# A change to a kernel

A Trainium2 kernel in raw Bass. Each change is traced through the code before it is run; then its result is given, and at the end why.

## The inputs

From the reference program:

~~~python
kernel_name = 'mk_flamingo_gated_d2_seqx_r8_8bfa4c'
~~~

The reference program's inputs, by name, type and shape:

~~~text
x: float32 [4, 256, 256]
ctx_512: float32 [4, 256, 64]
g_xattn: float32 [2]
g_ffn: float32 [2]
L0_xattn_W_k: float32 [64, 64]
L0_xattn_b_k: float32 [64]
L0_xattn_ln_gamma: float32 [256]
L0_xattn_ln_beta: float32 [256]
L0_ffn_gate_w: float32 [1024, 256]
L0_ffn_gate_b: float32 [1024]
L0_ffn_val_w: float32 [1024, 256]
L0_ffn_val_b: float32 [1024]
L0_ffn_out_w: float32 [256, 1024]
L0_ffn_out_b: float32 [256]
L1_xattn_Wq: float32 [2048, 256]
L1_xattn_w_kc_q: float32 [16, 128, 192]
L1_xattn_w_kc_kv: float32 [16, 128, 64]
L1_xattn_W_qr: float32 [16, 192, 64]
L1_xattn_W_kr: float32 [16, 64, 64]
L1_xattn_Wo: float32 [256, 2048]
L1_ffn_gating_w: float32 [256, 8]
L1_ffn_w1: float32 [8, 256, 1024]
L1_ffn_b1: float32 [8, 1024]
L1_ffn_w2: float32 [8, 1024, 256]
L1_ffn_b2: float32 [8, 256]
~~~

## The kernel

This version passes the check below. Parts that the changes do not touch are left out, as marked.

~~~python
from contextlib import ExitStack
import numpy as np
import concourse.bass as bass
from concourse import mybir
ALU = mybir.AluOpType
ACT = mybir.ActivationFunctionType
AX = mybir.AxisListType
F32 = mybir.dt.float32
F16 = mybir.dt.float16
BF16 = mybir.dt.bfloat16
U32 = mybir.dt.uint32
P = 128
B, S, D = 4, 256, 256
T = B * S
NT = T // P
TPB = S // P
KC = D // P
DC = 64
FH = 4 * D
# ... lines 20 to 32 left out
WS = 64.0
# ... lines 34 to 36 left out
def program(nc, A, out):
    ctx = ExitStack()
    with ctx:
        def sb(name, shape, dt=F32):
            return ctx.enter_context(nc.sbuf_tensor(name, shape, dt))
        def sem(name):
            return ctx.enter_context(nc.semaphore(name))
# ... lines 44 to 59 left out
        bank = [psum[:, 512 * i:512 * i + 512] for i in range(8)]
# ... lines 61 to 63 left out
        identf = sb("identf", [P, P])
        ident16 = sb("ident16", [P, P], F16)
        identb = sb("identb", [P, P], BF16)
        neg16 = sb("neg16", [P, P], F16)
        onesf = sb("onesf", [P, P])
        ctx_n = sb("ctx_n", [P, NT, DC])
# ... lines 70 to 91 left out
        kvt = [kvT0[:, i * T // 2:(i + 1) * T // 2].bitcast(F16) for i in range(2)]
        kv0_f = lp([NT * DC])
        kv0 = kv0_f.rearrange("p (a b) -> p a b", a=NT)
        kvr = [kv0_f[:, i * NT * DC // 2:(i + 1) * NT * DC // 2].bitcast(F16).rearrange("p (a b) -> p a b", a=NT)
# ... lines 96 to 106 left out
        kvdup = w0([NT * 2, DC]).rearrange("p (t j) d -> p t j d", t=NT)
        w0([6 * 256])
        outT = w0([2, S])
# ... lines 110 to 138 left out
        kcos = sb("kcos", [P, TPB, DC])
        ksin = sb("ksin", [P, TPB, DC])
# ... lines 141 to 149 left out
        wraw = [r1[:, 2048 * i:2048 * (i + 1)] for i in range(3)]
# ... lines 151 to 156 left out
        wabs = sb("wabs", [P, 3])
        gw = sb("gw", [P, 3])
# ... lines 159 to 191 left out
        gwt = sb("gwt", [P, KC, NE])
# ... lines 193 to 217 left out
        side = sb("side", [P, 1])
        ws = sb("ws", [P, NT])
        wn = sb("wn", [P, NT, TOPK])
# ... lines 221 to 228 stand in the diff
        c_dve, c_pool, c_act = sem("c_dve"), sem("c_pool"), sem("c_act")
        s_init = sem("s_init")
        v_st, g_rs = [sem(f"v_st{i}") for i in range(4)], [sem(f"g_rs{i}") for i in range(4)]
        v_u0, v_u1, v_u2, v_ob, g_xb = sem("v_u0"), sem("v_u1"), sem("v_u2"), sem("v_ob"), sem("g_xb")
        s_tanh = sem("s_tanh")
        p_kvT, a_kvT, p_kv, v_kv = sem("p_kvT"), sem("a_kvT"), sem("p_kv"), sem("v_kv")
        v_y0, p_yT0, a_yT0, p_oT, a_oT = sem("v_y0"), sem("p_yT0"), sem("a_yT0"), sem("p_oT"), sem("a_oT")
        p_sim, v_sst, g_srs, v_z, g_z, v_nm0, a_exp0 = (sem("p_sim"), sem("v_sst"), sem("g_srs"), sem("v_z"),
                                                       sem("g_z"), sem("v_nm0"), sem("a_exp0"))
        a_abs, p_abs, v_tern = sem("a_abs"), sem("p_abs"), sem("v_tern")
        v_q, p_qT, a_qT, p_gv, v_gv, a_silu = sem("v_q"), sem("p_qT"), sem("a_qT"), sem("p_gv"), sem("v_gv"), sem("a_silu")
        g_u, v_hq, p_hT, a_hT, p_fo = sem("g_u"), sem("v_hq"), sem("p_hT"), sem("a_hT"), sem("p_fo")
        v_qs2, a_rnd = sem("v_qs2"), sem("a_rnd")
        a_neg, p_set, a_hi, p_lo, a_lo, p_ks, a_ks = (sem("a_neg"), sem("p_set"), sem("a_hi"), sem("p_lo"), sem("a_lo"),
                                                     sem("p_ks"), sem("a_ks"))
        v_y2, p_yT2, a_yT2, v_yT2 = sem("v_y2"), sem("p_yT2"), sem("a_yT2"), sem("v_yT2")
        v_kr, p_kr, a_kr, v_krl = sem("v_kr"), sem("p_kr"), sem("a_kr"), sem("v_krl")
        p_qb, v_t1, v_t2, g_rope = sem("p_qb"), sem("v_t1"), sem("v_t2"), sem("g_rope")
        p_qz, a_qz, v_qz = sem("p_qz"), sem("a_qz"), sem("v_qz")
        p_sc, v_max, a_exp, p_at, a_at, v_at, p_cx = (sem("p_sc"), sem("v_max"), sem("a_exp"), sem("p_at"),
                                                     sem("a_at"), sem("v_at"), sem("p_cx"))
        v_norm, p_ct, a_ct, v_ct, p_out = sem("v_norm"), sem("p_ct"), sem("a_ct"), sem("v_ct"), sem("p_out")
        v_y3, g_row, p_yT3, a_yT3, p_lg = sem("v_y3"), sem("g_row"), sem("p_yT3"), sem("a_yT3"), sem("p_lg")
        v_el, a_el, v_oh, p_pos, v_idx, v_meta = sem("v_el"), sem("a_el"), sem("v_oh"), sem("p_pos"), sem("v_idx"), sem("v_meta")
        a_we, v_we = sem("a_we"), sem("v_we")
# ... lines 254 to 260 stand in the diff
        def unit(u):
            bk = bank[6 + u % 2]
            if u >= 3 * NG:
                return bk[:, 0:D], [n[:, u - 3 * NG, :] for n in nn]
            g, r = u // 3, u % 3
            if r < KC:
                return (bk.rearrange("p (a b) -> p a b", a=2),
                        [m[:, r, :, g * G * HALF:g * G * HALF + 2 * P] for m in m1])
# ... lines 269 to 275 stand in the diff
            g, h = n // G, n % G
            return [c for c in {2: [QT * (g + 2)], 3: [QT * (g + 2) + 1, QT * (g + 2) + 2]}.get(h, []) if c < QT * NGB]
# ... lines 278 to 283 left out
        block = ctx.enter_context(nc.Block())
        @block.sync
# ... lines 286 to 299 stand in the diff
                sp.dma_start(kcq[:, hs16, :], A["w_kc_q"].rearrange("h k n -> k h n")[:, hs16, :]).then_inc(d_m[i], 16)
            for dst, name in ((gb_b, "gate_b"), (vb_b, "val_b"), (ob_b, "out_b")):
                sp.dma_start(dst, A[name].partition_broadcast(P)).then_inc(d_gb, 16)
            sp.dma_start(woT, A["WoT"].rearrange("(h k) n -> k h n", k=P)).then_inc(d_n, 16)
            sp.dma_start(kckv, A["w_kc_kv"].rearrange("h k n -> k h n")).then_inc(d_n, 16)
            sp.wait_ge(v_tern, 3)
            sp.wait_ge(a_abs, 3)
            sp.dma_start(zl, A["ZL"].rearrange("a k n -> k a n")).then_inc(d_z, 16)
            sp.dma_start(zr, A["ZR"].rearrange("a k n -> k a n")).then_inc(d_z, 16)
            for i in range(SLOTS // (2 * CAP)):
                sp.dma_start(buf_d[2 * CAP * i:2 * CAP * (i + 1), :], A["empty"]).then_inc(d_zero, 16)
            sp.wait_ge(p_set, 3 * NG)
            sp.dma_start(cosq, A["cosq"]).then_inc(d_t, 16)
            sp.dma_start(sinq, A["sinq"]).then_inc(d_t, 16)
            sp.wait_ge(p_set, KB)
            sp.wait_ge(v_u1, NT)
            sp.wait_ge(p_ks, 2 * NG)
            sp.dma_start(b2b, A["b2"].partition_broadcast(P)).then_inc(d_b, 16)
            for j in range(2):
                sp.dma_start(b2c[j * W3:(j + 1) * W3], A["b2"][:, j * P:(j + 1) * P].partition_broadcast(W3)).then_inc(d_b, 16)
            def weights(e):
                if e >= 1:
                    sp.wait_ge(v_we, 4 * e)
                sp.dma_start(eraw[:, 0, :].rearrange("p (a b) -> p a b", a=KC),
                             A["w1"][e].rearrange("(a p) n -> p a n", p=P)).then_inc(d_e, 16)
                sp.dma_start(eraw[:, 1, :].rearrange("p (a b) -> p a b", a=MH),
                             A["w2"][e].rearrange("(a p) n -> p a n", p=P)).then_inc(d_e, 16)
            def dispatched(e):
                if e == 0:
                    sp.wait_ge(d_scat, 16 * NT * TOPK)
                elif e >= 2:
                    sp.wait_ge(p_bT, 2 * (e - 1))
                    sp.wait_ge(v_meta, e - 1)
                sp.dma_start(slots_u[:, e % 2, 0:2, :], buf_d[e * CAP:e * CAP + 2 * P, :].rearrange("(a p) c -> p a c", p=P))\
                    .then_inc(d_slot[e % 2], 16)
                sp.dma_start(slots_u[0:W3, e % 2, 2, :], buf_d[e * CAP + 2 * P:(e + 1) * CAP, :]).then_inc(d_slot[e % 2], 16)
# ... lines 336 to 339 left out
            for b in range(B):
                sp.wait_ge(v_u2, b + 1)
# ... lines 342 to 344 left out
                sp.dma_start(out_v[:, pair_of(b), :], x_sb[:, pair_of(b), :]).then_inc(d_out, 16)
# ... lines 346 to 349 left out
            sp.wait_ge(d_out, 16 * B)
            for r in range(6):
                sp.wait_ge(d_add[r], 16 * NE // 2)
        @block.gpsimd
        def _(pool):
            chain = [0]
            def link(ins):
                chain[0] += 1
                ins.then_inc(c_pool, 1)
                pool.wait_ge(c_pool, chain[0])
            nc.gpsimd.memset(onesf[:, :], 1.0).then_inc(s_init, 1)
            nc.gpsimd.memset(onesb[:, :], 1.0).then_inc(s_init, 1)
            nc.gpsimd.memset(mhalf[:, :], -0.5).then_inc(s_init, 1)
            nc.gpsimd.memset(magic[:, :], MAGIC).then_inc(s_init, 1)
            pool.wait_ge(s_init, 4)
# ... lines 365 to 367 left out
            def std(k, b):
                pool.wait_ge(v_st[k], b + 1)
                inv_std(TPB * b, TPB * b + TPB, g_rs[k], mv, vareps, rstd, 1e-5)
# ... lines 371 to 373 left out
            def scale_shift(b):
                pool.wait_ge(v_z, b + 1)
                if b == 0:
                    pool.wait_ge(d_l, 64)
# ... lines 378 to 381 left out
            def add_out_bias(b):
                pool.wait_ge(v_ob, 1)
                pool.wait_ge(v_q, TPB * (b + 1))
                xs = x_sb[:, TPB * b:TPB * b + TPB, :]
                nc.gpsimd.tensor_tensor(xs, xs, ob_b.unsqueeze(1).broadcast_to([P, TPB, D]), ALU.add).then_inc(g_xb, 1)
            for b in range(B):
                std(0, b)
            for s in range(B):
# ... lines 390 to 400 stand in the diff
                nc.gpsimd.tensor_tensor(v_sb[:, t % 2, UD:FH], v_sb[:, t % 2, UD:FH], g_sb[:, t % 2, UD:FH], ALU.mult)\
# ... lines 402 to 413 stand in the diff
                pool.wait_ge(v_t1, c + 1)
                if c >= QT:
# ... lines 416 to 418 left out
            def route_rows(b):
                for t in (TPB * b, TPB * b + 1):
                    pool.wait_ge(v_y3, t + 1)
                    link(nc.gpsimd.tensor_copy(rows[:, t, 0:D], y_sb[:, t, :]))
# ... lines 423 to 464 left out
            for e in range(NE):
                for m in range(MH):
                    n = e * MH + m
                    pool.wait_ge(v_h, n + 1)
                    nc.gpsimd.tensor_tensor(hs[1][:, m, :], hr[:, n % 2, :], hs[0][:, m, :], ALU.subtract)\
# ... lines 470 to 475 left out
        @block.scalar
        def _(act):
# ... lines 478 to 495 stand in the diff
            act.dma_start(iota8[:, :], A["iota8"]).then_inc(d_c, 16)
            act.dma_start(spare[:, :], A["spare"]).then_inc(d_c, 16)
            act.dma_start(tokid[:, :], A["tokid"]).then_inc(d_c, 16)
            act.dma_start(side[:, :], A["side"]).then_inc(d_c, 16)
            act.wait_ge(s_init, 4)
            act.wait_ge(d_g, 32)
            A_(tgx[:, :], gx[:, :], ACT.Tanh).then_inc(s_tanh, 1)
            A_(tgf[:, :], gf[:, :], ACT.Tanh).then_inc(s_tanh, 1)
            act.wait_ge(d_l, 64)
            for i in range(2):
                act.wait_ge(p_kvT, i + 1)
                A_(kvT0[0:DC, 512 * i:512 * i + 512], bank[i][0:DC, :], ACT.Identity, bias=bkc[0:DC, :])\
                    .then_inc(a_kvT, 1)
            def rows_turned(b):
                act.wait_ge(p_yT0, b + 1)
                A_(yt_f[:, :, b * S:(b + 1) * S], bank[4 + b % 2].rearrange("p (a b) -> p a b", a=KC), ACT.Copy)\
                    .then_inc(a_yT0, 1)
            def out_turned(b):
                act.wait_ge(p_oT, b + 1)
                if b >= 2:
# ... lines 516 to 522 stand in the diff
                act.wait_ge(v_nm0, b + 1)
                for t in (TPB * b, TPB * b + 1):
                    A_(y_sb[:, t, :], y_sb[:, t, :], ACT.Exp, bias=nm0[:, t:t + 1], accum_out=sum0[:, t:t + 1])\
                        .then_inc(a_exp0, 1)
            def unit_high(u):
                act.wait_ge(p_set, u + 1)
                src, dst = unit(u)
                A_(dst[0], src, ACT.Copy, scale=WS).then_inc(a_hi, 1)
            def unit_low(u):
                act.wait_ge(p_lo, u + 1)
                src, dst = unit(u)
                A_(dst[1], src, ACT.Copy, scale=WS).then_inc(a_lo, 1)
            for s in range(B + 1):
                if s < B:
# ... lines 537 to 562 stand in the diff
            def q_turned(t):
                act.wait_ge(p_qT, t + 1)
                if t >= 2:
                    act.wait_ge(p_gv, 2 * t - 2)
                A_(qT[:, t % 2, :], bank[0][:, 0:P].bitcast(BF16), ACT.Copy).then_inc(a_qT, 1)
            def yth_of(b):
                act.wait_ge(p_yT2, b + 1)
                A_(yth[:, :, b * S:(b + 1) * S], bank[Y2_BANK[b]].rearrange("p (a b) -> p a b", a=KC), ACT.Copy)\
                    .then_inc(a_yT2, 1)
            for s in range(NT + 2):
                if s == 0:
                    q_turned(0)
                if s + 1 < NT:
# ... lines 576 to 583 stand in the diff
                if s >= 2:
                    act.wait_ge(p_hT, s - 1)
                    A_(hqT[:, s % 2, :], bank[5][:, :].bitcast(BF16), ACT.Copy).then_inc(a_hT, 1)
                for u in units_at(s)[1:]:
                    unit_high(u)
# ... lines 589 to 603 stand in the diff
                if g >= 2:
                    act.wait_ge(p_sc, G * (g - 1))
                A_(qz[0][:, g % 2, :].rearrange("p (a b) -> p a b", a=2), qz_ps, ACT.Copy).then_inc(a_qz, 1)
# ... lines 607 to 616 left out
            def at_high(n):
# ... lines 618 to 620 left out
                A_(at[0][:, n % 2, :], bank[5][:, :], ACT.Copy).then_inc(a_at, 1)
            def ct_high(g):
# ... lines 623 to 625 left out
                A_(ct[0], bank[2][:, :], ACT.Copy).then_inc(a_ct, 1)
            def split_high(k):
# ... lines 628 to 631 left out
                A_(we[q // 2][0][:, e % 2, (q % 2) * EH:(q % 2 + 1) * EH],
                   eraw[:, q // 2, (q % 2) * EH:(q % 2 + 1) * EH], ACT.Copy, scale=WS).then_inc(a_we, 1)
            def route_turned(b):
# ... lines 635 to 637 left out
                A_(yt4, bank[0][:, :].rearrange("p (a b) -> p a b", a=KC), ACT.Copy).then_inc(a_yT3, 1)
            def route_exp(b):
                act.wait_ge(v_el, b + 1)
                A_(el[:, pair_of(b), :], el[:, pair_of(b), :], ACT.Exp).then_inc(a_el, 1)
# ... lines 642 to 662 left out
            def rows_high(e):
# ... lines 664 to 666 left out
                A_(bufT[:, 0, :], bank[0][:, :].bitcast(F16)[:, 0:KC * CAP], ACT.Copy).then_inc(a_bT, 1)
            rows_high(0)
            for e in range(NE):
                for m in range(MH):
# ... lines 671 to 674 left out
                    A_(hs[0][:, m, :], bank[2 + n % 3][:, 0:CAP], ACT.Relu, bias=b1w[:, n:n + 1]).then_inc(a_h, 1)
# ... lines 676 to 680 left out
        def _(dve):
            V = nc.vector
            chain = [0]
            def link(ins):
                chain[0] += 1
                ins.then_inc(c_dve, 1)
                dve.wait_ge(c_dve, chain[0])
            def normed(t, sig):
                V.tensor_scalar(y_sb[:, t, :], x_sb[:, t, :], mv[:, t, 0:1], rstd[:, t:t + 1],
                                ALU.subtract, ALU.mult).then_inc(sig, 1)
# ... lines 691 to 701 left out
            for h in range(2):
                dve.wait_ge(d_x[h], 16)
# ... lines 704 to 708 left out
            dve.wait_ge(d_l, 64)
            V.tensor_tensor(kv0, bank[2][:, :].rearrange("p (a b) -> p a b", a=NT),
# ... lines 711 to 717 stand in the diff
                    ins = V.tensor_tensor(ya[:, b, :, DC // 2:DC], xr[:, b, :, 0:DC // 2], ksin[:, :, DC // 2:DC],
                                          ALU.mult)
                link(ins)
            def context_rotated():
                for b in range(B):
                    ins = V.tensor_tensor(xr[:, b], xr[:, b], kcos[:, :, :], ALU.mult)
                link(ins)
                link(V.tensor_tensor(ctx_n[:, :, :], ctx_n[:, :, :], yb.rearrange("p (t d) -> p t d", t=NT), ALU.add))
                for j in range(2):
# ... lines 727 to 733 stand in the diff
                dst = (gtern, vtern, otern)[i].rearrange("p a b -> p (a b)")
                link(V.tensor_scalar(dst, wraw[i], nthr[:, i:i + 1], None, ALU.is_lt))
            def above(i):
                dst = (gtern, vtern, otern)[i].rearrange("p a b -> p (a b)")
# ... lines 738 to 744 stand in the diff
                for i in range(TPB):
                    ins = V.bn_aggr(mv2[:, TPB * b + i, :], stats2[:, TPB * b + i, :])
# ... lines 747 to 753 stand in the diff
                                          ALU.subtract, ALU.mult)
                ins.then_inc(v_z, 1)
            def sim_max(b):
                dve.wait_ge(g_z, b + 1)
                ts = slice(TPB * b, TPB * b + TPB)
                V.tensor_reduce(nm0[:, ts], y_sb[:, ts, :], AX.X, ALU.max, negate=True).then_inc(v_nm0, 1)
            def sim_update(b):
                dve.wait_ge(a_exp0, TPB * (b + 1))
                if b == 0:
                    dve.wait_ge(s_tanh, 2)
                ts = slice(TPB * b, TPB * b + TPB)
                link(V.reciprocal(r0[:, ts], sum0[:, ts]))
                link(V.tensor_scalar(r0[:, ts], r0[:, ts], tgx[:, 0:1], None, ALU.mult))
                for t in (TPB * b, TPB * b + 1):
                    V.scalar_tensor_tensor(x_sb[:, t, :], y_sb[:, t, :], r0[:, t:t + 1], x_sb[:, t, :],
                                           ALU.mult, ALU.add).then_inc(v_u0, 1)
            def q_stats(b):
                dve.wait_ge(v_u0, TPB * (b + 1))
                stats_of(b, v_st[1])
            def q_rows(b):
                ts = slice(TPB * b, TPB * b + TPB)
                dve.wait_ge(g_rs[1], b + 1)
                for t in (TPB * b, TPB * b + 1):
                    ins = V.tensor_scalar(y_sb[:, t, :], x_sb[:, t, :], mv[:, t, 0:1], rstd[:, t:t + 1],
                                          ALU.subtract, ALU.mult)
                link(ins)
                link(V.tensor_reduce(am[:, ts], y_sb[:, ts, :], AX.X, ALU.max, apply_absolute_value=True))
                link(V.tensor_scalar(am[:, ts], am[:, ts], 1e-5, 1 / 127.0, ALU.max, ALU.mult))
                link(V.reciprocal(qs[:, ts], am[:, ts]))
                V.tensor_scalar(sgs[:, ts], am[:, ts], gw[:, 0:1], None, ALU.mult)
                V.tensor_scalar(svs[:, ts], am[:, ts], gw[:, 1:2], None, ALU.mult)
                for t in (TPB * b, TPB * b + 1):
                    ins = V.tensor_scalar(y_sb[:, t, :], y_sb[:, t, :], qs[:, t:t + 1], MAGIC, ALU.mult, ALU.add)
# ... lines 787 to 818 stand in the diff
            V.tensor_scalar(ob_b, ob_b, tgf[:, 0:1], None, ALU.mult).then_inc(v_ob, 1)
            def evict(s, dst, first, scale, bias):
                dve.wait_ge(p_gv, 2 * s + (2 if first == 3 else 1))
                for i in range(2):
                    ins = V.scalar_tensor_tensor(dst[:, s % 2, 512 * i:512 * i + 512], bank[first + i][:, :], scale[:, s:s + 1],
                                                 bias[:, 512 * i:512 * i + 512], ALU.mult, ALU.add)
                ins.then_inc(v_gv, 1)
            def h_rows(t):
# ... lines 827 to 829 left out
                V.tensor_scalar(hq[:, t % 2, :], v_sb[:, t % 2, :], MAGIC, 127.0, ALU.subtract, ALU.min).then_inc(v_hq, 1)
# ... lines 831 to 840 left out
            def ffn_out(t):
                dve.wait_ge(p_fo, t + 1)
                dve.wait_ge(g_xb, t // TPB + 1)
                V.scalar_tensor_tensor(x_sb[:, t, :], bank[5][:, 0:D], sos[:, t:t + 1], x_sb[:, t, :], ALU.mult, ALU.add)\
                    .then_inc(v_u1, 1)
            def ytl_of(b):
# ... lines 847 to 859 stand in the diff
                dve.wait_ge(p_qb, c + 1)
                if c >= 2:
# ... lines 862 to 868 left out
            for s in range(NT + 2):
                if s < NT:
                    evict(s, g_sb, 1, sgs, gb_b)
                if s == NT + 1:
# ... lines 873 to 884 stand in the diff
                    turn(1)
# ... lines 886 to 892 stand in the diff
                if s >= 3 and s % 2 == 1:
                    dve.wait_ge(v_u1, s - 1)
# ... lines 895 to 902 stand in the diff
                hi, lo = [q[:, g % 2, :].rearrange("p (a b) -> p a b", a=2) for q in qz]
                V.tensor_tensor(lo, qz_ps, hi, ALU.subtract).then_inc(v_qz, 1)
# ... lines 905 to 910 left out
            def at_low(n):
                dve.wait_ge(a_at, n + 1)
                V.tensor_tensor(at[1][:, n % 2, :], bank[5][:, :], at[0][:, n % 2, :], ALU.subtract).then_inc(v_at, 1)
# ... lines 914 to 923 left out
            def ct_low(g):
                dve.wait_ge(a_ct, g + 1)
                V.tensor_tensor(ct[1], bank[2][:, :], ct[0], ALU.subtract).then_inc(v_ct, 1)
# ... lines 927 to 931 left out
            def split_low(k):
# ... lines 933 to 935 left out
                V.scalar_tensor_tensor(we[q // 2][1][:, e % 2, part], eraw[:, q // 2, part], WS,
                                       we[q // 2][0][:, e % 2, part], ALU.mult, ALU.subtract).then_inc(v_we, 1)
# ... lines 938 to 1043 left out
            def rows_low(e):
# ... lines 1045 to 1047 left out
                V.tensor_copy(bufT[:, 1, :], bank[1][:, :].bitcast(F16)[:, 0:KC * CAP]).then_inc(v_bT, 1)
# ... lines 1049 to 1081 left out
        def _(pe):
            M = nc.tensor.matmul
            TR = nc.tensor.transpose
            pe.wait_ge(d_k, 32)
            for i in range(2):
                M(bank[i][0:DC, :], wkT[0:DC, :], ctxT[0:DC, 512 * i:512 * i + 512], start=True, stop=True)\
                    .then_inc(p_kvT, 1)
            for t in range(NT):
# ... lines 1090 to 1096 stand in the diff
                    pe.wait_ge(a_yT0, b - 1)
                for it in range(TPB):
                    for jc in range(KC):
                        ins = TR(bank[4 + b % 2][:, jc * S + it * P:jc * S + (it + 1) * P],
                                 y_sb[:, TPB * b + it, jc * P:(jc + 1) * P], identf[:, :])
                ins.then_inc(p_yT0, 1)
            def values0(b):
                pe.wait_ge(a_yT0, b + 1)
                if b == 0:
                    pe.wait_ge(v_kv, 1)
                for jc in range(KC):
                    ins = M(bank[2][0:DC, 0:S], kv0[:, TPB * b + jc, :], yt_f[:, jc, b * S:(b + 1) * S],
                            start=(jc == 0), stop=(jc == KC - 1))
                ins.then_inc(p_oT, 1)
            def sims0(b):
# ... lines 1112 to 1121 stand in the diff
                bk = bank[6 + u % 2]
                if u % 6 == 0 and u < 3 * NG:
# ... lines 1124 to 1133 stand in the diff
                        ins = M(bk[i * DC:(i + 1) * DC, 0:D], kckv[:, h, :], woT[:, h, :], start=True, stop=False,
                                skip_group_check=True)
                elif u % 3 < KC:
                    kc = u % 3
                    for hh in range(G):
                        h = u // 3 * G + hh
                        ins = M(bk.rearrange("p (a b) -> p a b", a=2)[:, :, hh * DC:(hh + 1) * DC],
# ... lines 1141 to 1152 left out
            def unit_rest(u):
                if u == 0:
                    pe.wait_ge(a_neg, 1)
                pe.wait_ge(a_hi, u + 1)
                dst, (high, _) = unit(u)
# ... lines 1158 to 1166 stand in the diff
                if s < B:
                    turn_rows0(s)
# ... lines 1169 to 1185 stand in the diff
                if u < 2:
                    pe.wait_ge(a_lo, KB - 1 + u)
                elif u in (3, 4):
                    pe.wait_ge(v_yT2, u - 2)
                else:
                    pe.wait_ge(a_ks, {2: 2, 5: 4, 6: 5, 7: 7}[u])
                bk, g = bank[KS_BANK[u]], u // 2
                for j in range(2):
                    M(bk[:, j * DC:(j + 1) * DC], zl[:, 4 * u + j, :], zr[:, g, j * DC:(j + 1) * DC],
                      start=True, stop=True)
                for j in range(2):
                    ins = M(bk[:, P:2 * P], zl[:, 4 * u + 2 + j, :], zr[:, g, (1 + j) * P:(2 + j) * P],
                            start=(j == 0), stop=(j == 1))
                ins.then_inc(p_ks, 1)
# ... lines 1200 to 1219 left out
            def turn_h(t):
                pe.wait_ge(v_hq, t + 1)
                if t >= 1:
                    pe.wait_ge(v_u1, t)
                for j in range(FH // P):
                    ins = TR(bank[5][:, :].bitcast(BF16)[:, j * P:(j + 1) * P], hq[:, t % 2, j * P:(j + 1) * P],
                             identb[:, :])
                ins.then_inc(p_hT, 1)
# ... lines 1228 to 1243 left out
            def queries(c):
                g, t = c // QT, c % QT
                b, col = g // NG, (g % NG) * G * HALF + t * P
                if c == 0:
                    pe.wait_ge(a_qT, NT)
                    pe.wait_ge(a_lo, KB)
# ... lines 1250 to 1259 left out
                for half in range(2):
                    n = 0
                    for a, w in PASSES:
                        for kc in range(KC):
                            ins = M(tile_bank(c)[:, half * S:(half + 1) * S], m1[w][:, kc, half, col:col + P],
                                    (yth, ytl)[a][:, kc, b * S:(b + 1) * S], start=(n == 0), stop=(n == 5))
                            n += 1
                ins.then_inc(p_qb, 1)
# ... lines 1268 to 1273 stand in the diff
                if s + 1 < NT:
# ... lines 1275 to 1286 stand in the diff
                if s == 6:
                    unit_rest(KB - 1)
                for u in keys_at(s)[0:1]:
                    key_side(u)
                if s >= 2:
                    ffn_product(s - 2)
                for u in keys_at(s)[1:]:
                    key_side(u)
# ... lines 1295 to 1297 left out
            def latent(g):
# ... lines 1299 to 1314 left out
                for half in range(2):
                    z = zp[:, (g % NG) * 2 + half, :]
                    cols = slice(half * S, (half + 1) * S)
                    M(x[:, 0:S], z[0:DC, P:2 * P], rope[0:DC, 2, cols], start=False, stop=(half == 1),
                      skip_group_check=True)
                    ins = M(y[:, 0:S], z[DC:P, P:2 * P], rope[DC:P, 2, cols], start=False, stop=(half == 1),
                            skip_group_check=True)
                ins.then_inc(p_qz, 1)
            def scores(p):
                g, pair = p // 2, p % 2
# ... lines 1325 to 1332 stand in the diff
                    col = pair * S + st * P
                    for i, (a, w) in enumerate(PASSES):
                        done = st == TPB - 1 and i == 2
                        top = M(bank[3][:, st * S:(st + 1) * S], qz[a][0:DC, g % 2, col:col + P],
                                kvt[w][0:DC, b * S:(b + 1) * S], start=(i == 0), stop=(i == 2))
                        if done:
                            top.then_inc(p_sc, 1)
                        low = M(bank[4][:, st * S:(st + 1) * S], qz[a][DC:P, g % 2, col:col + P],
# ... lines 1341 to 1405 left out
            def route_count(b):
# ... lines 1407 to 1410 left out
                M(bank[0][:, 0:TPB * NE], trib[:, :], oh2[:, t0 * NE:(t0 + TPB) * NE], start=True, stop=False,
                  skip_group_check=True)
                for j in range(t0):
                    M(bank[0][:, 0:TPB * NE], onesb[:, :], oh2[:, j * NE:(j + TPB) * NE], start=False, stop=False,
# ... lines 1415 to 1420 stand in the diff
            turn_y2(B - 1)
            for c in range(4, 2 * QT):
# ... lines 1423 to 1508 left out
def tables():
# ... lines 1510 to 1521 left out
    kcos, ksin = [t.reshape(TPB, P, DC).transpose(1, 0, 2).astype(np.float32) for t in (kc, ks)]
# ... lines 1523 to 1571 left out
~~~

## The check

Each version is built for the chip and then run in the instruction-level simulator with its race detector on. The run must end, and the outputs must be finite and agree with the reference within bounds. A version can fail by a data race, a semaphore race, a deadlock, NaN or inf, wrong values, a read of memory that it has not written, or a refusal by the build. The simulator fills memory that was never written with NaN and refuses most reads of bytes that still belong to an earlier tile.

## Change 1, to the kernel above

~~~diff
--- before.py
+++ after.py
@@ -221,8 +221,8 @@
         buf_d = nc.dram_tensor("dispatch", (SLOTS + P, RW // 2), U32).ap()
         x_v = A["x"].rearrange("b (h p) d -> p (b h) d", p=P)
         out_v = out[0:T, :].rearrange("(t p) d -> p t d", p=P)
-        d_x, d_c, d_k, d_w, d_gb = [sem(f"d_x{i}") for i in range(2)], sem("d_c"), sem("d_k"), sem("d_w"), sem("d_gb")
-        d_g, d_l = sem("d_g"), sem("d_l")
+        d_x, d_c, d_k, d_w, d_gb = [sem(f"d_x{i}") for i in range(2)], sem("d_c"), sem("d_k"), [sem(f"d_w{i}") for i in range(3)], sem("d_gb")
+        d_g, d_l, d_i, d_r, v_thr = sem("d_g"), sem("d_l"), sem("d_i"), sem("d_r"), sem("v_thr")
         d_n, d_m, d_z, d_t = sem("d_n"), [sem(f"d_m{i}") for i in range(2)], sem("d_z"), sem("d_t")
         d_e, d_b, d_zero, d_scat, d_slot = sem("d_e"), sem("d_b"), sem("d_zero"), sem("d_scat"), [sem(f"d_slot{i}") for i in range(2)]
         d_add, d_out = [sem(f"d_add{i}") for i in range(6)], sem("d_out")
@@ -254,7 +254,8 @@
         p_bT, a_bT, v_bT = sem("p_bT"), sem("a_bT"), sem("v_bT")
         p_h, a_h, v_h, g_h, p_oe, v_oe = sem("p_h"), sem("a_h"), sem("v_h"), sem("g_h"), sem("p_oe"), sem("v_oe")
         UD = 5 * FH // 8
-        NCONST = 16 * 13
+        NCONST = 16 * 7
+        SIM_BANK = (0, 1, 3, 4)
         KB = 3 * NG + NH // 2
         KS_BANK = (6, 7, 7, 6, 7, 6, 7, 7)
         Y2_BANK = (6, 7, 6, 7)
@@ -269,7 +270,7 @@
             return (bk.rearrange("p (a b c) -> p a b c", a=KC, b=2),
                     [m[:, :, :, g * G * HALF + 2 * P:(g + 1) * G * HALF] for m in m1])
         def units_at(s):
-            return {0: (6, 7), 1: (8, 9), 2: (10, 11), 3: (12, 13), 4: (14, 15, 16), 5: (17, 18, 19)}.get(s, ())
+            return {s: (8 + 2 * s, 9 + 2 * s) for s in range(6)}.get(s, ())
         def keys_at(s):
             return {6: (0, 1), 7: (2,), 8: (3, 4), 9: (5, 6)}.get(s, ())
         def tiles_at(n):
@@ -286,14 +287,10 @@
         def _(sp):
             for h in range(2):
                 sp.dma_start(x_sb[:, 4 * h:4 * h + 4, :], x_v[:, 4 * h:4 * h + 4, :]).then_inc(d_x[h], 16)
-            sp.dma_start(wraw[0].rearrange("p (a b) -> p a b", a=KC),
-                         A["gate_wT"].rearrange("(a p) n -> p a n", p=P)).then_inc(d_w, 16)
-            sp.wait_ge(d_w, 16)
-            sp.dma_start(wraw[1].rearrange("p (a b) -> p a b", a=KC),
-                         A["val_wT"].rearrange("(a p) n -> p a n", p=P)).then_inc(d_w, 16)
-            sp.wait_ge(d_w, 32)
-            sp.dma_start(wraw[2].rearrange("p (a b) -> p a b", a=FH // P),
-                         A["out_wT"].rearrange("(a p) n -> p a n", p=P)).then_inc(d_w, 16)
+            for i, name in enumerate(("gate_wT", "val_wT", "out_wT")):
+                rows_in = KC if i < 2 else FH // P
+                sp.dma_start(wraw[i].rearrange("p (a b) -> p a b", a=rows_in),
+                             A[name].rearrange("(a p) n -> p a n", p=P)).then_inc(d_w[i], 16)
             for i in range(2):
                 hs16 = slice(i * NH // 2, (i + 1) * NH // 2)
                 sp.dma_start(wq[:, hs16, :], A["Wq"].rearrange("(h k) n -> k h n", k=P)[:, hs16, :]).then_inc(d_m[i], 16)
@@ -390,11 +387,12 @@
                 scale_std(s)
                 if s >= 1:
                     scale_shift(s - 1)
+            std(1, 0)
             scale_shift(B - 1)
-            for b in range(3):
+            for b in range(1, B):
                 std(1, b)
-                if b >= 1:
-                    add_out_bias(b - 1)
+                if b == 2:
+                    add_out_bias(0)
             def gate_value(t):
                 pool.wait_ge(a_silu, t + 1)
                 pool.wait_ge(v_gv, 2 * t + 2)
@@ -402,12 +400,12 @@
                     .then_inc(g_u, 1)
             for s in range(1, NT + 1):
                 gate_value(s - 1)
-                if s == 2:
-                    std(1, B - 1)
+                if s == 1:
+                    add_out_bias(1)
                 if s in (2, 4):
                     add_out_bias(1 + s // 2)
-                if s >= 3 and s % 2 == 1:
-                    std(2, (s - 3) // 2)
+                if s >= 4 and s % 2 == 0:
+                    std(2, (s - 4) // 2)
             pool.wait_ge(d_t, 32)
             def rotate(c):
                 pool.wait_ge(v_t2, 2 * c + 2)
@@ -478,18 +476,18 @@
             A_ = nc.scalar.activation
             act.dma_start(ctxT[0:DC, :], A["ctxT"]).then_inc(d_k, 16)
             act.dma_start(wkT[0:DC, :], A["W_kT"]).then_inc(d_k, 16)
+            act.dma_start(identf[:, :], A["identf"]).then_inc(d_i, 16)
             act.dma_start(gx[:, :], A["g_xattn"].partition_broadcast(P)).then_inc(d_g, 16)
             act.dma_start(gf[:, :], A["g_ffn"].partition_broadcast(P)).then_inc(d_g, 16)
             act.dma_start(bkc[0:DC, :], A["b_k"].rearrange("(p a) -> p a", a=1)).then_inc(d_l, 16)
             act.dma_start(bkb, A["b_k"].partition_broadcast(P)).then_inc(d_l, 16)
             act.dma_start(gab, A["ln_gamma"].partition_broadcast(P)).then_inc(d_l, 16)
             act.dma_start(beb, A["ln_beta"].partition_broadcast(P)).then_inc(d_l, 16)
-            act.dma_start(identf[:, :], A["identf"]).then_inc(d_c, 16)
-            act.dma_start(ident16[:, :], A["ident16"]).then_inc(d_c, 16)
-            act.dma_start(identb[:, :], A["identb"]).then_inc(d_c, 16)
-            act.dma_start(ctx_n[:, :, :], A["ctx"].rearrange("(t p) d -> p t d", p=P)).then_inc(d_c, 16)
-            act.dma_start(kcos[:, :, :], A["kcos"]).then_inc(d_c, 16)
-            act.dma_start(ksin[:, :, :], A["ksin"]).then_inc(d_c, 16)
+            act.dma_start(ctx_n[:, :, :], A["ctx"].rearrange("(t p) d -> p t d", p=P)).then_inc(d_r, 16)
+            act.dma_start(kcos[:, :, :], A["kcos"]).then_inc(d_r, 16)
+            act.dma_start(ksin[:, :, :], A["ksin"]).then_inc(d_r, 16)
+            act.dma_start(ident16[:, :], A["ident16"]).then_inc(d_r, 16)
+            act.dma_start(identb[:, :], A["identb"]).then_inc(d_r, 16)
             act.dma_start(b1s[:, :], A["b1T"]).then_inc(d_c, 16)
             act.dma_start(gwt[:, :, :], A["gating_w"].rearrange("(a p) n -> p a n", p=P)).then_inc(d_c, 16)
             act.dma_start(trib[:, :], A["trib"]).then_inc(d_c, 16)
@@ -516,7 +514,7 @@
                     act.wait_ge(p_sim, b - 1)
                 A_(outT[0:DC, b % 2, :], bank[2][0:DC, 0:S], ACT.Copy, scale=1 / 16.0).then_inc(a_oT, 1)
             def weight_mean(i):
-                act.wait_ge(d_w, 16 * (i + 1))
+                act.wait_ge(d_w[i], 16)
                 A_((gtern, vtern, otern)[i].rearrange("p a b -> p (a b)"), wraw[i], ACT.Abs, accum_out=wabs[:, i:i + 1])\
                     .then_inc(a_abs, 1)
             def sim_exp(b):
@@ -537,26 +535,23 @@
                     rows_turned(s)
                 if s >= 1:
                     out_turned(s - 1)
-                if s == 0:
-                    act.wait_ge(d_c, NCONST)
-                    A_(neg16[:, :], ident16[:, :], ACT.Copy, scale=-1.0 / WS).then_inc(a_neg, 1)
-                if s >= 2:
-                    sim_exp(s - 2)
-                if s < 3:
-                    weight_mean(s)
-            for u in range(6):
+                if s in (1, 3):
+                    weight_mean(s // 2)
+            weight_mean(2)
+            act.wait_ge(v_kr, 2)
+            A_(kvr[0], kvdup[:, :, 0, :], ACT.Copy).then_inc(a_kr, 1)
+            for i in range(2):
+                act.wait_ge(p_kr, i + 1)
+                A_(kvt[0][:, 512 * i:512 * i + 512], bank[2 - 2 * i][:, :], ACT.Copy).then_inc(a_kr, 1)
+            act.wait_ge(d_r, 80)
+            A_(neg16[:, :], ident16[:, :], ACT.Copy, scale=-1.0 / WS).then_inc(a_neg, 1)
+            sim_exp(0)
+            for u in range(8):
                 unit_high(u)
                 if u >= 1:
                     unit_low(u - 1)
-                if u == 1:
-                    sim_exp(B - 1)
-            act.wait_ge(v_kr, 2)
-            A_(kvr[0], kvdup[:, :, 0, :], ACT.Copy).then_inc(a_kr, 1)
-            act.wait_ge(p_kr, 1)
-            A_(kvt[0][:, 0:512], bank[6][:, :], ACT.Copy).then_inc(a_kr, 1)
-            unit_low(5)
-            act.wait_ge(p_kr, 2)
-            A_(kvt[0][:, 512:T], bank[7][:, :], ACT.Copy).then_inc(a_kr, 1)
+                if u in (1, 3, 6):
+                    sim_exp({1: 1, 3: 2, 6: 3}[u])
             def key_side(u):
                 act.wait_ge(p_ks, u + 1)
                 A_(zp[:, u, :], bank[KS_BANK[u]][:, 0:2 * P], ACT.Copy).then_inc(a_ks, 1)
@@ -576,8 +571,7 @@
                     q_turned(s + 1)
                 for u in units_at(s)[0:1]:
                     unit_high(u)
-                    if u > 6:
-                        unit_low(u - 1)
+                    unit_low(u - 1)
                 if s < NT:
                     act.wait_ge(v_gv, 2 * s + 1)
                     A_(g_sb[:, s % 2, :], g_sb[:, s % 2, :], ACT.Silu).then_inc(a_silu, 1)
@@ -589,15 +583,17 @@
                     unit_low(u - 1)
                 if s == 6:
                     unit_low(KB - 1)
-                for u in keys_at(s):
-                    key_side(u)
-                if s in (6, 7, 9):
-                    yth_of({6: 0, 7: 1, 9: 2}[s])
+                    key_side(0)
                 if 1 <= s <= NT:
                     t = s - 1
                     act.wait_ge(v_qs2, t + 1)
                     A_(v_sb[:, t % 2, :], v_sb[:, t % 2, :], ACT.Identity, bias=magic[:, :], scale=qs2[:, t:t + 1])\
                         .then_inc(a_rnd, 1)
+                for u in keys_at(s):
+                    if u > 0:
+                        key_side(u)
+                if s in (6, 7, 9):
+                    yth_of({6: 0, 7: 1, 9: 2}[s])
             key_side(2 * NG - 1)
             def qz_high(g):
                 act.wait_ge(p_qz, g + 1)
@@ -711,7 +707,7 @@
                             bkb.unsqueeze(1).broadcast_to([P, NT, DC]), ALU.add).then_inc(v_kv, 1)
             xr = ctx_n[:, :, :].rearrange("p (b i) d -> p b i d", b=B)
             def context_sines():
-                dve.wait_ge(d_c, NCONST)
+                dve.wait_ge(d_r, 80)
                 ya = yb.rearrange("p (b i d) -> p b i d", b=B, i=TPB)
                 for b in range(B):
                     V.tensor_tensor(ya[:, b, :, 0:DC // 2], xr[:, b, :, DC // 2:DC], ksin[:, :, 0:DC // 2], ALU.mult)
@@ -727,7 +723,7 @@
                     V.tensor_copy(kvdup[:, :, j, :], ctx_n[:, :, :]).then_inc(v_kr, 1)
             def thresholds():
                 dve.wait_ge(p_abs, 1)
-                link(V.tensor_scalar(gw[:, :], bank[3][:, 0:3], 1.0 / (FH * D), 1e-5, ALU.mult, ALU.max))
+                link(V.tensor_scalar(gw[:, :], bank[5][:, 0:3], 1.0 / (FH * D), 1e-5, ALU.mult, ALU.max))
                 V.tensor_scalar(thr[:, :], gw[:, :], 0.5, None, ALU.mult)
                 link(V.tensor_scalar(nthr[:, :], gw[:, :], -0.5, None, ALU.mult))
             def below(i):
@@ -738,7 +734,7 @@
                 V.scalar_tensor_tensor(dst, wraw[i], thr[:, i:i + 1], dst, ALU.is_gt, ALU.subtract).then_inc(v_tern, 1)
             def sim_stats(b):
                 dve.wait_ge(p_sim, b + 1)
-                sm = bank[b % 2].rearrange("p (a b) -> p a b", a=TPB)
+                sm = bank[SIM_BANK[b]].rearrange("p (a b) -> p a b", a=TPB)
                 for i in range(TPB):
                     ins = V.bn_stats(stats2[:, TPB * b + i, :], sm[:, i, :])
                 link(ins)
@@ -747,7 +743,7 @@
                 ins.then_inc(v_sst, 1)
             def sim_normed(b):
                 dve.wait_ge(g_srs, b + 1)
-                sm = bank[b % 2].rearrange("p (a b) -> p a b", a=TPB)
+                sm = bank[SIM_BANK[b]].rearrange("p (a b) -> p a b", a=TPB)
                 for i in range(TPB):
                     t = TPB * b + i
                     ins = V.tensor_scalar(y_sb[:, t, :], sm[:, i, :], mv2[:, t, 0:1], rstd2[:, t:t + 1],
@@ -787,32 +783,44 @@
                 link(ins)
                 for t in (TPB * b, TPB * b + 1):
                     V.tensor_scalar(q_sb[:, t, :], y_sb[:, t, :], MAGIC, 127.0, ALU.subtract, ALU.min).then_inc(v_q, 1)
-            for s in range(B):
-                sim_stats(s)
-                if s == 0:
-                    context_sines()
-                if s == 2:
-                    thresholds()
-                    below(0)
-                if s == 3:
-                    below(1)
-                sim_normed(s)
-                if s == 0:
-                    context_rotated()
-                if s >= 1:
-                    sim_max(s - 1)
-                if s >= 2:
-                    sim_update(s - 2)
-                    above(s - 2)
+            def keys_low():
+                dve.wait_ge(a_kr, 1)
+                V.tensor_tensor(kvr[1], kvdup[:, :, 0, :], kvr[0], ALU.subtract).then_inc(v_krl, 1)
+                for i in range(2):
+                    dve.wait_ge(a_kr, i + 2)
+                    V.tensor_tensor(kvt[1][:, 512 * i:512 * i + 512], bank[2 - 2 * i][:, :],
+                                    kvt[0][:, 512 * i:512 * i + 512], ALU.subtract).then_inc(v_krl, 1)
+            sim_stats(0)
+            context_sines()
+            sim_stats(1)
+            sim_normed(0)
+            context_rotated()
+            sim_normed(1)
+            sim_stats(2)
+            sim_max(0)
+            sim_normed(2)
+            sim_stats(3)
+            thresholds()
+            below(0)
+            sim_max(1)
+            sim_update(0)
             q_stats(0)
+            sim_normed(3)
+            above(0)
+            sim_max(2)
+            keys_low()
+            sim_update(1)
+            q_stats(1)
+            below(1)
+            sim_max(3)
+            q_rows(0)
+            above(1)
+            sim_update(2)
+            q_stats(2)
             below(2)
-            sim_max(B - 1)
-            sim_update(B - 2)
+            sim_update(3)
+            q_stats(3)
             above(2)
-            q_stats(1)
-            q_rows(0)
-            sim_update(B - 1)
-            q_stats(2)
             q_rows(1)
             dve.wait_ge(d_gb, 48)
             V.tensor_scalar(gwo[:, :], tgf[:, 0:1], gw[:, 2:3], None, ALU.mult)
@@ -847,13 +855,6 @@
                 dve.wait_ge(a_yT2, b + 1)
                 V.tensor_tensor(ytl[:, :, b * S:(b + 1) * S], bank[Y2_BANK[b]].rearrange("p (a b) -> p a b", a=KC),
                                 yth[:, :, b * S:(b + 1) * S], ALU.subtract).then_inc(v_yT2, 1)
-            def keys_low():
-                dve.wait_ge(a_kr, 1)
-                V.tensor_tensor(kvr[1], kvdup[:, :, 0, :], kvr[0], ALU.subtract).then_inc(v_krl, 1)
-                for i in range(2):
-                    dve.wait_ge(a_kr, i + 2)
-                    V.tensor_tensor(kvt[1][:, 512 * i:512 * i + 512], bank[6 + i][:, :],
-                                    kvt[0][:, 512 * i:512 * i + 512], ALU.subtract).then_inc(v_krl, 1)
             def turn(c):
                 if c == 0:
                     dve.wait_ge(d_t, 32)
@@ -873,12 +874,12 @@
                     turn(0)
                 if s >= 2:
                     h_rows(s - 2)
+                if s in (7, 8):
+                    ytl_of(s - 7)
                 if s < NT:
                     if s >= 2:
                         dve.wait_ge(v_hq, s - 1)
                     evict(s, v_sb, 3, svs, vb_b)
-                if s == 0:
-                    keys_low()
                 if 1 <= s <= NT:
                     peak(s - 1)
                 if s == NT + 1:
@@ -886,7 +887,6 @@
                 if s >= 2:
                     ffn_out(s - 2)
                 if s == 1:
-                    q_stats(B - 1)
                     q_rows(2)
                 if s == 3:
                     q_rows(3)
@@ -895,8 +895,7 @@
                     stats_of((s - 3) // 2, v_st[2])
                 if s >= 4 and s % 2 == 0:
                     rows_normed(2, (s - 4) // 2, v_y2)
-                if s in (7, 8):
-                    ytl_of(s - 7)
+            dve.wait_ge(d_c, NCONST)
             V.tensor_scalar(tgx1[:, :], tgx[:, 1:2], 1.0 / WS, None, ALU.mult)
             def qz_low(g):
                 dve.wait_ge(a_qz, g + 1)
@@ -1090,7 +1089,7 @@
                 ins = M(bank[2][:, t * DC:(t + 1) * DC], ctxT[0:DC, t * P:(t + 1) * P], wkT[0:DC, :],
                         start=True, stop=True)
             ins.then_inc(p_kv, 1)
-            pe.wait_ge(d_c, NCONST)
+            pe.wait_ge(d_i, 16)
             def turn_rows0(b):
                 pe.wait_ge(v_y0, TPB * (b + 1))
                 if b >= 2:
@@ -1112,10 +1111,10 @@
                 pe.wait_ge(a_oT, b + 1)
                 if b == 0:
                     pe.wait_ge(a_kvT, 2)
-                if b >= 2:
-                    pe.wait_ge(v_z, b - 1)
+                if b == B - 1:
+                    pe.wait_ge(a_yT0, B - 1)
                 for it in range(TPB):
-                    ins = M(bank[b % 2][:, it * S:(it + 1) * S], outT[0:DC, b % 2, it * P:(it + 1) * P],
+                    ins = M(bank[SIM_BANK[b]][:, it * S:(it + 1) * S], outT[0:DC, b % 2, it * P:(it + 1) * P],
                             kvT0[0:DC, b * S:(b + 1) * S], start=True, stop=True)
                 ins.then_inc(p_sim, 1)
             def unit_product(u):
@@ -1124,10 +1123,8 @@
                     pe.wait_ge(d_m[u // 6], 32)
                 if u == 3 * NG:
                     pe.wait_ge(d_n, 32)
-                if 2 <= u < 6 or u >= 8:
+                if u >= 2:
                     pe.wait_ge(a_lo, u - 1)
-                if u in (6, 7):
-                    pe.wait_ge(v_krl, u - 4)
                 if u >= 3 * NG:
                     for i in range(2):
                         h = 2 * (u - 3 * NG) + i
@@ -1158,9 +1155,12 @@
                 M(dst, neg16[:, :], high, start=False, stop=True, skip_group_check=True).then_inc(p_lo, 1)
             def turn_keys(i):
                 pe.wait_ge(v_kr, 2)
-                pe.wait_ge(a_lo, 5 + i)
+                if i == 0:
+                    pe.wait_ge(a_oT, B)
+                else:
+                    pe.wait_ge(v_z, 1)
                 for j in range(4):
-                    ins = TR(bank[6 + i][:, j * P:(j + 1) * P], kvdup[:, 4 * i + j].rearrange("p a b -> p (a b)"),
+                    ins = TR(bank[2 - 2 * i][:, j * P:(j + 1) * P], kvdup[:, 4 * i + j].rearrange("p a b -> p (a b)"),
                              identf[:, :])
                 ins.then_inc(p_kr, 1)
             for s in range(B + 1):
@@ -1169,17 +1169,15 @@
                 if s >= 1:
                     values0(s - 1)
                     sims0(s - 1)
-                if s == 2:
-                    pe.wait_ge(s_init, 4)
-                    pe.wait_ge(a_abs, 3)
-                    M(bank[3][:, 0:3], onesf[:, :], wabs[:, :], start=True, stop=True).then_inc(p_abs, 1)
-            for u in range(6):
+            turn_keys(0)
+            turn_keys(1)
+            pe.wait_ge(s_init, 4)
+            pe.wait_ge(a_abs, 3)
+            M(bank[5][:, 0:3], onesf[:, :], wabs[:, :], start=True, stop=True).then_inc(p_abs, 1)
+            for u in range(8):
                 unit_product(u)
                 if u >= 1:
                     unit_rest(u - 1)
-            turn_keys(0)
-            unit_rest(5)
-            turn_keys(1)
             def key_side(u):
                 if u == 0:
                     pe.wait_ge(d_z, 32)
@@ -1268,6 +1266,8 @@
             for s in range(NT + 2):
                 if s == 0:
                     pe.wait_ge(v_z, B)
+                    pe.wait_ge(v_krl, 3)
+                    pe.wait_ge(d_r, 80)
                     turn_q(0)
                 if s < NT:
                     gate_value(s)
@@ -1275,12 +1275,11 @@
                     turn_q(s + 1)
                 for u in units_at(s)[0:1]:
                     unit_product(u)
-                    if u > 6:
-                        unit_rest(u - 1)
+                    unit_rest(u - 1)
+                if s >= 2:
+                    turn_h(s - 2)
                 if s >= NT:
                     queries(s - NT)
-                if s >= 2:
-                    turn_h(s - 2)
                 for u in units_at(s)[1:]:
                     unit_product(u)
                     unit_rest(u - 1)
@@ -1325,8 +1324,6 @@
                 b = g // NG
                 if pair == 0:
                     pe.wait_ge(v_qz, g + 1)
-                if p == 0:
-                    pe.wait_ge(v_krl, 3)
                 if p >= 1:
                     pe.wait_ge(a_exp, TPB * 2 * p)
                 for st in range(TPB):
@@ -1415,6 +1412,7 @@
                       skip_group_check=True)
                 M(bank[0][:, NE:2 * NE], onesb[:, :], oh2[:, 0:NE], start=False, stop=True,
                   skip_group_check=True).then_inc(p_pos, 1)
+            pe.wait_ge(d_c, NCONST)
             queries(2)
             latent(0)
             queries(3)
~~~

### Trace

1. Hunks in order.
- Semaphores: `d_w` becomes a list of three; `d_i`, `d_r`, `v_thr` are new.
- `NCONST` goes from 16*13 to 16*7, and `SIM_BANK = (0, 1, 3, 4)` is new.
- `units_at` gives (8,9) to (18,19) for s = 0..5.
- SP: the three weight loads no longer wait on each other.
- Pool: `std(1,0)` precedes `scale_shift(B-1)`; `add_out_bias` and `std(2,·)` move.
- ACT: constant DMAs are regrouped; `weight_mean`, key copies, `neg16`, `sim_exp`, `key_side` and `yth_of` move; the pre-loop covers eight units.
- DVE: `gw` is read from bank 5; similarities use `SIM_BANK`; `keys_low`, `q_stats` and `ytl_of` move; `d_c` is waited for later.
- PE: first wait is `d_i`; banks change for sims, keys and abs; `turn_h` precedes `queries`; new waits stand at s = 0.

2. DMA counts. `d_r` has ctx_n, kcos, ksin, ident16 and identb: 5*16 = 80, the awaited value. `d_c` keeps b1s, gwt, trib, iota8, spare, tokid and side: 7*16 = 112 = `NCONST`. `d_i` has one DMA and is awaited at 16. Each wait asks for the full count, which is what the Trainium skill's DMA page requires. `d_w[i]` has one DMA each, so the dropped SP waits are not needed to tell the loads apart. `v_thr` is never waited on.

3. Is every constant awaited by its reader? identf: PE waits `d_i` before `turn_rows0`, and `turn_keys` follows. ctx_n, kcos, ksin: DVE waits `d_r` in `context_sines`. ident16: ACT waits `d_r` 80 before `neg16`. identb: PE waits `d_r` 80 before `turn_q(0)` and `turn_h`. trib: PE waits `d_c` before `queries(2)`. DVE waits `d_c` before `tgx1`. Pool's `route_rows` sits behind `v_y3`, later on DVE. Readers of gwt and b1s are in left-out lines; the printed ones come after these waits.

4. PSUM for similarities. sims0(0) and (1) use banks 0 and 1, read by ACT for kvT0; `a_kvT` 2 closes that. sims0(2) uses bank 3, whose only former early use (abs) has moved. sims0(3) uses bank 4, last used by `turn_rows0(2)`; `pe.wait_ge(a_yT0, B - 1)` = 3 means rows_turned(2) has read it. DVE reads each bank after `p_sim` b+1, and no bank is reused inside the loop.

5. Keys and abs. `turn_keys(0)` writes bank 2 after `a_oT` 4, the last reader. `turn_keys(1)` writes bank 0 after `v_z` 1, so `sim_normed(0)`, bank 0's last reader, has finished. The abs matmul uses bank 5, last read by rows_turned(3); values0(3) waited for `a_yT0` 4. Main loop: `v_z` 4 frees banks 0, 1, 3 and 4, and `v_krl` 3 frees 2 and 0. Bank 5 is next written by `turn_h(0)` after `v_hq` 1, behind `thresholds` on DVE.

6. Aliases. `kvt` lies over `kvT0` and `kvr` over `kv0`. Does ACT's `kvr[0]` copy land while PE still reads kv0? At s = 4 ACT ran `out_turned(3)`, which waits for `p_oT` 4, so values0(3) is complete. The `kvt[0]` copy waits for `p_kr` 1, raised by a transpose after sims0(3); PE matmuls complete in program order. The `kvr[1]` and `kvt[1]` writes wait on `a_kr`. No read is left behind them.

7. Unit loop. PE: product(0); product(1), rest(0); ... product(7) waits `a_lo` 6, then rest(6). ACT: high(7), low(6). At s = 0: product(8) waits `a_lo` 7, met; rest(7) waits `a_hi` 8, met; ACT then does high(8), low(7). At s = 5: units 18, 19; s = 6 ends with rest(19), low(19). Product u shares its bank with u-2, whose low read is `a_lo` u-1, the awaited value. The old `v_krl` waits guarded banks 6 and 7, which the keys no longer use. Units 6 and 7 of m1 are written earlier than before; m1's placement is left out.

8. Cycle hunt, prologue. DVE reaches `thresholds` having done normed(0..2), stats(3) and `v_kr` 2. `p_abs` needs `turn_keys` (`v_kr` 2, `v_z` 1: met) and `a_abs` 3 (ACT, after its loop: met). `sim_max(1)` needs `g_z` 2: Pool runs scale_std(2), scale_shift(1), with `v_sst` 3 and `v_z` 2 met. `sim_update(0)` needs `sim_exp(0)`; before it ACT waits `v_kr`, `p_kr` 2, `d_r`, all met, and `v_nm0` 1 is set. `sim_normed(3)` needs scale_std(3), with `v_sst` 4 set.

9. Prologue continued. `sim_max(2)` needs scale_shift(2), with `v_z` 3 set. `sim_update(1)` needs sim_exp(1) after unit 1, with `v_nm0` 2 set. `sim_max(3)` needs scale_shift(3), which sits behind `std(1,0)`; that needs `v_st[1]` 1, and `q_stats(0)` is earlier on DVE. sim_exp(2) follows u = 3 with `v_nm0` 3 set; sim_exp(3) follows u = 6 with `v_nm0` 4 set. `q_rows(1)` needs std(1,1), whose stats are done. Pool's `add_out_bias(0)` waits `v_ob`, which DVE reaches without std(1,3). The chain drains.

10. Main loop, Pool. s = 1: gate_value(0), add_out_bias(1) with `v_q` 4 from pre-loop q_rows(1). s = 2: add(2) needs `v_q` 6, from q_rows(2) at DVE s = 1. s = 4: add(3) needs `v_q` 8 from s = 3; std(2,0) needs stats at s = 3, and DVE rows_normed(2,0) awaits it at the end of its s = 4. s = 8: std(2,2), stats from s = 7. ffn_out(6) needs `g_xb` 4, done at Pool s = 4. Gates g_u are never behind a later DVE step.

11. Late steps. ACT s = 6: key_side(0) needs PE's, which follows turn_h(4) and rest(19); their inputs come from ACT s = 5 and low(19). DVE s = 7: ytl_of(0) stands after h_rows(5); it needs yth_of(0) at ACT's s = 6 end, behind round(5), whose peak(5) is DVE s = 6. DVE s = 8: ytl_of(1) needs ACT s = 7, whose round(6) uses peak(6) of DVE s = 7. PE s = 9: turn_h(7) needs h_rows(7), which DVE issues after turn(0), met by queries(0) at s = 8; queries(1) then precedes turn(1). turn_y2's waits are left out.

12. Early load. SP's cosq load waits `p_set` 12, now reached at s = 1 instead of s = 2. Its destination's alias is left out; printed lines tie it to the query products counted there. No printed access conflicts.

13. Weighing. No fault was met. The riskiest new access is `turn_keys(1)` into bank 0 beside the similarity reads, closed by `pe.wait_ge(v_z, 1)`, with `v_krl` 3 closing its reuse. Residual doubt lies in hidden aliases of m1 and cosq. The forecast is a pass.

Verdict before the run: it passes the check (chance of passing: 80 in 100).

### Result

The version passed the check.

## Why change 1 passed

A near version failed with a data race:

~~~text
RaceCondition: Single-core race (core 0)
READ(gwt) without proper synchronization with prior op WRITE(gwt) that updates d_c to 32, but this READ only waited on d_c >= 0. The prior op is SDMA packets on HWDGE queue of Activation (qActDynamicHW) engines 0,1,2,3,4,5,6,7,8,9,10,11,12,13,14,15 (#15 on engine 0).
Prior Instruction I-842 : ACT DMACopy out=[dt.float32@gwt_set:[[16, 128], [8, 2], [1, 8]]] in=[dt.float32@in_gating_w_set:[[8, 128], [1024, 2], [1, 8]]] queue=qActDynamicHW mode=Copy oob_is_err=True cce_op=AluOpType.bypass single_packet=False ant_dge_precooked=True  update:S[d_c]+=16
[cut]
~~~

From that version to this one:

~~~diff
--- before.py
+++ after.py
@@ -255,5 +255,5 @@
         p_h, a_h, v_h, g_h, p_oe, v_oe = sem("p_h"), sem("a_h"), sem("v_h"), sem("g_h"), sem("p_oe"), sem("v_oe")
         UD = 5 * FH // 8
-        NCONST = 16 * 8
+        NCONST = 16 * 7
         SIM_BANK = (0, 1, 3, 4)
         KB = 3 * NG + NH // 2
@@ -896,4 +896,5 @@
                 if s >= 4 and s % 2 == 0:
                     rows_normed(2, (s - 4) // 2, v_y2)
+            dve.wait_ge(d_c, NCONST)
             V.tensor_scalar(tgx1[:, :], tgx[:, 1:2], 1.0 / WS, None, ALU.mult)
             def qz_low(g):
@@ -1412,4 +1413,5 @@
                 M(bank[0][:, NE:2 * NE], onesb[:, :], oh2[:, 0:NE], start=False, stop=True,
                   skip_group_check=True).then_inc(p_pos, 1)
+            pe.wait_ge(d_c, NCONST)
             queries(2)
             latent(0)
~~~

It could most easily have broken at the constants that lost their wait. The change removes the printed `d_c` waits in `context_sines`, before `neg16` and before `turn_rows0` on PE, and moves the early constants to `d_i` and `d_r`. Seven DMAs stay on `d_c`: b1s, gwt, trib, iota8, spare, tokid and side.

Two lines restore the order: `dve.wait_ge(d_c, NCONST)` before `tgx1` and `pe.wait_ge(d_c, NCONST)` before `queries(2)`. With `NCONST = 16 * 7` = 112 each asks for exactly the full count. The DMA skill page says an intermediate value does not tell which bytes have landed.

The near version lacks both waits and has 16 * 8 = 128, which seven DMAs cannot reach. Its message says a read of `gwt` "only waited on d_c >= 0" while the write "updates d_c to 32"; gwt is indeed second in the `d_c` list. The message, as far as it is printed before its cut, names the writer, I-842, but neither the reading engine nor the reading instruction. The reader is likely the gating product on PE, in left-out lines after the new wait. So the race rule comes from the message, and the lines that satisfy it from the code. The waits with the old 128 are not run; by the count they would hang.

On a chip. No chip run of this version is shown, and a pass in the simulator leaves that open.

The trace in hindsight. Steps 2 and 3 decided it: the recount of seven `d_c` DMAs, 112, and the two waits. Step 3 left the readers of gwt to left-out lines, and no reader of gwt or b1s is printed; the result settles that the simulator found no race there. Step 13 ranked `turn_keys(1)` riskiest, while the near run broke on gwt.

Step 11 is false in "their inputs come from ACT s = 5 and low(19)": rest(19) waits `a_hi` 20, raised by high(19), and key_side(0) waits `a_lo` KB - 1 = 19, met by low(18), both in ACT's s = 5; key_side(1) is the one that needs low(19). The order still holds.

Step 1 is false in "PE: first wait is `d_i`": PE's first wait is `pe.wait_ge(d_k, 32)`, and the `d_i` wait takes the place of the `d_c` wait that stood after the `p_kv` products, before `turn_rows0`.

The doubts about the hidden aliases of m1 and cosq are settled for the simulator only.

To carry over. When constant loads are split over several semaphores and an early wait on the old one goes, list every tensor still on it, recount the target, and find a wait that orders each later reader.
